# A change to a kernel

A Trainium2 kernel in raw Bass. Each change is traced through the code before it is run; then its result is given, and at the end why.

## The inputs

From the reference program:

~~~python
kernel_name = 'mk_audio_tower_d1_tok_audfeat4096_r4_a85da6'
~~~

The reference program's inputs, by name, type and shape:

~~~text
x: float32 [32, 750, 320]
L0_tok_w1: float32 [1024, 2560]
L0_tok_w2: float32 [1024, 512]
L0_tok_ln_pre_w: float32 [2560]
L0_tok_ln_post_w: float32 [1024]
L0_attn_wq_a: float32 [256, 1024]
L0_attn_q_a_ln_w: float32 [256]
L0_attn_wq_b: float32 [4096, 256]
L0_attn_wkv_a: float32 [128, 1024]
L0_attn_kv_a_ln_w: float32 [64]
L0_attn_wkv_b: float32 [6144, 64]
L0_attn_wo: float32 [1024, 4096]
L0_ffn_base_W: float32 [1024, 1024]
L0_ffn_base_b: float32 [1024]
L0_ffn_router_W: float32 [15, 1024]
L0_ffn_router_b: float32 [15]
L0_ffn_A: float32 [8, 16, 1024]
L0_ffn_B: float32 [8, 1024, 16]
L0_ffn_expert_map: int32 [15]
~~~

## The kernel

This version passes the check below. Parts that the changes do not touch are left out, as marked.

~~~python
import math
from contextlib import ExitStack
import numpy as np
import concourse.bass as bass
from concourse import mybir
F32 = mybir.dt.float32
F32R = mybir.dt.float32r
BF16 = mybir.dt.bfloat16
I32 = mybir.dt.int32
ALU = mybir.AluOpType
ACT = mybir.ActivationFunctionType
AX = mybir.AxisListType
P = 128
BATCH, SEQ = 32, 94
TOK = BATCH * SEQ
TILES = -(-TOK // P)
TOKP = TILES * P
DIN = 2560
KIN = DIN // P
HID = 512
DM = 1024
# ... lines 22 to 24 left out
PAIRS = NH // 2
# ... lines 26 to 29 left out
NR = 2 * EXP - 1
RMS_EPS, LN_EPS = 1e-6, 1e-5
SCALE = float((NOPE + RO) ** -0.5 * (0.1 * math.log(128.0) + 1.0) ** 2)
KCH = 5
NCH = KIN // KCH
SPARE = 1
MASKED = -1.0e30
def stage(k, m, d, unroll, n):
    place = (m - d) % unroll
    body = k + (m - d - place) // unroll
    item = body * unroll + place
    if isinstance(k, int) and not 0 <= item < n:
        return None
    return item, place, body
def first(item, n):
    return isinstance(item, int) and item < n
def run_steps(eng, n, depth, unroll, body, last=0):
    peel = -(-(depth + 2) // unroll)
    for k in range(peel):
        for m in range(unroll):
            body(k, m)
    with eng.Fori(peel, n // unroll - last) as k:
        for m in range(unroll):
            body(k, m)
    for k in range(n // unroll - last, n // unroll):
        for m in range(unroll):
            body(k, m)
    for s in range(n, n + depth):
        body(s // unroll, s % unroll)
class Link:
    def __init__(self, eng, sem, per_step):
        self.eng, self.sem, self.per_step = eng, sem, per_step
        self.base, self.n = 0, 0
    def step(self, number):
        self.base, self.n = number * self.per_step, 0
# ... lines 65 to 79 left out
def inv_sqrt(nc, link, v, w, y, t):
    vi, yi = v.bitcast(I32), y.bitcast(I32)
    nc.vector.tensor_scalar(w, v, -0.5, None, ALU.mult)
    link(nc.vector.tensor_scalar(yi, vi, 1, None, ALU.arith_shift_right))
    link(nc.vector.tensor_scalar(yi, yi, -1, 0x5F3759DF, ALU.mult, ALU.add))
    for _ in range(3):
        newton(nc, link, w, y, t)
INV_SQRT_LINKS = 8
class Memory:
    whole = None
    def __init__(self, nc, ctx, name):
        self.nc, self.ctx, self.name = nc, ctx, name
    def sb(self, name, shape, dt=F32):
        return self.ctx.enter_context(self.nc.sbuf_tensor(f"{self.name}_{name}", shape, dt))
    def ps(self, name, shape, dt=F32):
        return self.ctx.enter_context(self.nc.psum_tensor(f"{self.name}_{name}", shape, dt))
    def sem(self, name):
        return self.ctx.enter_context(self.nc.semaphore(f"{self.name}_{name}"))
    def stored(self, name, n):
        return [Memory.whole.enter_context(self.nc.semaphore(f"{self.name}_{name}{i}")) for i in range(n)]
    def sems(self, name, n):
        return [self.sem(f"{name}{i}") for i in range(n)]
class Splitter:
    RING = 4
    MOST = 8
    def __init__(self, nc):
        self.nc = nc
        mem = Memory(nc, Memory.whole, "split")
        self.loaded = mem.sems("loaded", self.MOST)
        self.hi_done = mem.sem("hi_done")
        self.lo_done = mem.sem("lo_done")
        self.loads = [0] * self.MOST
        self.done = 0
    def pieces(self, raw, sources):
        part = WeightPieces()
        part.of, part.raw, part.sources = self, raw, sources
        part.before, part.loads, part.ring = self.done, list(self.loads), len(raw)
        self.done += len(sources)
        assert part.before % self.RING == 0
        for n in range(len(sources)):
            self.loads[n % len(raw)] += 16
        return part
class WeightPieces:
    def into(self, parts):
        self.parts = parts
    def load(self, sp, n):
        split = self.before + n - self.ring + 1
        if split > 0:
            sp.wait_ge(self.of.lo_done, split)
        sp.dma_start(self.at(n), self.sources[n]).then_inc(self.of.loaded[n % self.ring], 16)
    def at(self, n):
        return self.raw[n % self.ring][:, 0:self.sources[n].shape[-1]]
    def split_hi(self, act, n):
        hi, _, factor = self.parts[n]
        r = self.ring
        act.wait_ge(self.of.loaded[n % r], self.loads[n % r] + 16 * (n // r + 1))
        by = {} if factor is None else {"scale": factor}
        self.of.nc.scalar.activation(hi, self.at(n), ACT.Copy, **by).then_inc(self.of.hi_done, 1)
    def split_lo(self, dve, n):
        hi, lo, factor = self.parts[n]
        nc = self.of.nc
        dve.wait_ge(self.of.hi_done, self.before + n + 1)
        if factor is None:
            ins = nc.vector.tensor_tensor(lo, self.at(n), hi, ALU.subtract)
        else:
            ins = nc.vector.scalar_tensor_tensor(lo, self.at(n), factor, hi, ALU.mult, ALU.subtract)
        ins.then_inc(self.of.lo_done, 1)
    def wait(self, eng, n):
        eng.wait_ge(self.of.lo_done, self.before + n + 1)
def three_pass(nc, outs, xhi, xlo, his, los, start, stop, onto=False):
    for x, ws, a, b in ((xlo, his, start, False), (xhi, los, False, False), (xhi, his, False, stop)):
# ... lines 151 to 322 stand in the diff
        mem = Memory(nc, ctx, "down")
        w2_hi = mem.sb("w2_hi", [P, 4, DM], F32R)
        w2_lo = mem.sb("w2_lo", [P, 4, DM], F32R)
        wa_hi = mem.sb("wa_hi", [P, KM, W], F32R)
        wa_lo = mem.sb("wa_lo", [P, KM, W], F32R)
        post = mem.sb("post", [P, DM])
        kvw = mem.sb("kvw", [P, KR])
        g_raw = [mem.sb(f"g_raw{i}", [P, 4, P]) for i in range(2)]
        g_hi = [mem.sb(f"g_hi{i}", [P, 4, P], F32R) for i in range(2)]
        g_lo = [mem.sb(f"g_lo{i}", [P, 4, P], F32R) for i in range(2)]
        junk = mem.sb("junk", [P, DM], BF16)
# ... lines 334 to 368 left out
        g_in = mem.sems("g_in", 2)
# ... lines 370 to 375 left out
        r_done = mem.sem("r_done")
# ... lines 377 to 388 left out
        turns_in = mem.sems("turns_in", 2)
# ... lines 390 to 395 left out
        fold_in = mem.sems("fold_in", 2)
# ... lines 397 to 402 left out
        link_sem = mem.sem("link")
        block = ctx.enter_context(nc.Block())
        D_Y, D_X, D_A, D_Q = 1, 3, 3, 4
        DEPTH = 4
# ... lines 407 to 418 left out
        @block.sync
        def _(sp):
            def body(k, m):
                s = stage(k, m, 0, U, TILES)
                if s is not None:
# ... lines 424 to 430 stand in the diff
                            if n == Splitter.RING - 1:
                                for dst, name in ((post, "post_ln"), (kvw, "kv_ln"), (qln, "q_ln")):
                                    sp.dma_start(dst[:], d[name]).then_inc(const_in, 16)
                s = stage(k, m, D_A, U, TILES)
                if s is not None:
# ... lines 436 to 440 left out
                if s is not None:
# ... lines 442 to 444 left out
                    for dst, name in ((wqn, "wq_nope"), (wk, "wk"), (wqp, "wq_rope"), (wv, "wv")):
                        sp.dma_start(dst[b][:], d[name][p]).then_inc(fold_in[b], 16)
                    if first(p, 1):
                        ws.wait(sp, NW - 1)
# ... lines 449 to 452 left out
        def _(pool):
            nc.gpsimd.memset(eps[:], RMS_EPS).then_inc(eps_set, 1)
            pool.wait_ge(const_in, 48)
            def body(k, m):
                s = fold(k, m)
                if s is not None:
# ... lines 459 to 462 left out
                    nc.gpsimd.tensor_tensor(wq_out[b][:, :, P:2 * P], wqp[b][:], qln[:].unsqueeze(2).broadcast_to((P, 2, P)),
                                            ALU.mult).then_inc(rope_out, 1)
                s1 = stage(k, m, D_Y, U, TILES)
# ... lines 466 to 469 left out
                if s is not None:
# ... lines 471 to 473 left out
                    pool.dma_start(d["wq_pair"][p], wq_out[b][:]).then_inc(wq_stored[b], 16)
                s = stage(k, m, D_A, U, TILES)
                if s is not None:
# ... lines 477 to 488 left out
                    for one in range(2):
                        out, x, sines = pairs[0][:, :, one], pairs[1][:, :, 1 - one], pairs[2][:, :, one]
                        last = nc.gpsimd.tensor_tensor(out, x, sines, ALU.mult)
# ... lines 492 to 507 left out
        def _(act):
# ... lines 509 to 515 left out
            def body(k, m):
# ... lines 517 to 535 left out
                if f is not None:
# ... lines 537 to 542 left out
                    for c in range(2):
                        last = nc.scalar.activation(wq_out[b][:, c, 0:P], ps_f[:, P * c:P * c + P], ACT.Copy,
                                                    scale=qln[:, c:c + 1])
                    last.then_inc(f_out, 1)
                s = stage(k, m, D_Y, U, TILES)
                if s is not None:
# ... lines 549 to 556 left out
                    nc.scalar.activation(junk[:], ps_y[:], ACT.Square, scale=DM ** -0.5,
                                         accum_out=ms[b][:, 0:1]).then_inc(ysq_done, 1)
# ... lines 559 to 676 left out
            def step(k, m):
                link.step(k * U + m)
                body(k, m)
                link.fill()
# ... lines 681 to 772 left out
        mem = Memory(nc, ctx, "attn")
# ... lines 774 to 779 left out
        w_raw = [mem.sb(f"w_raw{i}", [P, 2, 2 * P]) for i in range(2)]
        w_hi = [mem.sb(f"w_hi{i}", [P, 2, 2 * P], F32R) for i in range(2)]
        w_lo = [mem.sb(f"w_lo{i}", [P, 2, 2 * P], F32R) for i in range(2)]
# ... lines 783 to 795 left out
        zero = mem.sb("zero", [P, PAIRS, TOKP - TOK])
# ... lines 797 to 799 left out
        ps_t = mem.ps("ps_t", [P, 2, 512])
        ps_o = mem.ps("ps_o", [P, 512])
        ps_v = [ps_s[:, 0, :], ps_s[:, 1, :], ps_t[:, 0, :], ps_t[:, 1, :]]
        w_in = mem.sems("w_in", 2)
# ... lines 804 to 830 left out
        block = ctx.enter_context(nc.Block())
# ... lines 832 to 834 left out
        DEPTH = D_O
# ... lines 836 to 1092 left out
        mem = Memory(nc, ctx, "out")
        w_hi = mem.sb("w_hi", [P, PAIRS, DM], F32R)
        w_lo = mem.sb("w_lo", [P, PAIRS, DM], F32R)
        wvo.into([(w_hi[:, n, :], w_lo[:, n, :], None) for n in range(PAIRS)])
        raw = [mem.sb(f"raw{c}", [P, CH, P]) for c in range(NC)]
        x_hi = [mem.sb(f"x_hi{c}", [P, CH, P], F32R) for c in range(NC)]
        x_lo = [mem.sb(f"x_lo{c}", [P, CH, P], F32R) for c in range(NC)]
        y = [mem.sb(f"y{i}", [P, DM]) for i in range(2)]
        h = [mem.sb(f"h{i}", [P, DM]) for i in range(2)]
        ps_h = [mem.ps(f"ps_h{i}", [P, DM]) for i in range(2)]
        raw_in = mem.sems("raw_in", NC)
        y_in = mem.sems("y_in", 2)
        hi_done = mem.sem("hi_done")
        lo_done = mem.sem("lo_done")
        x_used = mem.sem("x_used")
        h_done = mem.sem("h_done")
        h_stored = mem.sems("h_stored", 2)
        block = ctx.enter_context(nc.Block())
        DEPTH = 1
        @block.sync
        def _(sp):
            def body(k, m):
                s = stage(k, m, 0, 2, TILES)
                if s is not None:
                    load(s)
                s = stage(k, m, 1, 2, TILES)
                if s is not None:
                    t, b, kb = s
                    sp.wait_ge(h_done, t + 1)
                    sp.dma_start(d["h"][t], h[b][:]).then_inc(h_stored[b], 16)
# ... lines 1123 to 1205 left out
def ffn(nc, d, wf, h, h_in, ident):
    with ExitStack() as ctx:
        mem = Memory(nc, ctx, "ffn")
        w_hi = mem.sb("w_hi", [P, KM, FW], F32R)
        w_lo = mem.sb("w_lo", [P, KM, FW], F32R)
# ... lines 1211 to 1220 left out
        place = mem.sb("place", [P, EXP, NR])
# ... lines 1222 to 1230 left out
        pr = mem.sb("pr", [P, NR])
# ... lines 1232 to 1259 left out
        link_sem = mem.sem("link")
        table_sem = mem.sem("table")
        block = ctx.enter_context(nc.Block())
        D_X, D_M, D_L = 1, 2, 3
        DEPTH = 4
# ... lines 1265 to 1294 left out
        def _(pool):
            pool.wait_ge(bias_in, 16)
            def body(k, m):
                s = stage(k, m, 0, U, TILES)
                if s is not None:
                    t, u, kb = s
                    pool.wait_ge(h_in[u % 3], 16 * nth(kb, u, 3))
                    if not first(t, 3):
                        pool.wait_ge(o_done, t - 2)
                    nc.gpsimd.tensor_tensor(res[u % 3][:], h[u % 3][:], bias[:], ALU.add).then_inc(res_done, 1)
            run_steps(pool, TILES, DEPTH, U, body)
# ... lines 1306 to 1337 left out
        def _(dve):
# ... lines 1339 to 1419 left out
            def step(k, m):
                link.step(k * U + m)
                body(k, m)
                link.fill()
            run_steps(dve, TILES, DEPTH, U, step)
        @block.tensor
        def _(pe):
# ... lines 1427 to 1451 left out
            def body(k, m):
# ... lines 1453 to 1462 left out
                sl = stage(k, m, D_L, U, TILES)
                if sl is not None:
# ... lines 1465 to 1468 left out
                    nc.tensor.transpose(ps_x[0][:, 0, :], hw[:], ident[:]).then_inc(hw_turned, 1)
                if s is not None:
                    base(s, range(4, 7))
                if sl is not None:
                    t, u, kb = sl
                    pe.wait_ge(hlo_done, t + 1)
                    if first(t, 1):
                        wf.wait(pe, KM)
# ... lines 1477 to 1482 left out
                    base(s, range(7, KM))
            run_steps(pe, TILES, DEPTH, U, body)
def build(nc, d):
    with ExitStack() as ctx:
        Memory.whole = ctx
# ... lines 1488 to 1494 stand in the diff
            mem = Memory(nc, kept, "kept")
            qn_hi = mem.sb("qn_hi", [P, 2, TOKP], F32R)
            qn_lo = mem.sb("qn_lo", [P, 2, TOKP], F32R)
            k_t = mem.sb("k_t", [P, TOKP])
            tok_down(nc, d, split, ring, ident, qn_hi, qn_lo, k_t)
            wvo = split.pieces(ring, [d["wvo"][:, n, :] for n in range(PAIRS)])
# ... lines 1501 to 1503 left out
        h_in = shared.sems("h_in", 3)
# ... lines 1505 to 1524 left out
def kernel(x, L0_tok_w1, L0_tok_w2, L0_tok_ln_pre_w, L0_tok_ln_post_w, L0_attn_wq_a, L0_attn_q_a_ln_w,
           L0_attn_wq_b, L0_attn_wkv_a, L0_attn_kv_a_ln_w, L0_attn_wkv_b, L0_attn_wo, L0_ffn_base_W,
           L0_ffn_base_b, L0_ffn_router_W, L0_ffn_router_b, L0_ffn_A, L0_ffn_B, L0_ffn_expert_map):
    import concourse.bacc as bacc
    from concourse.bass_utils import run_bass_kernel_spmd
    f32 = np.float32
    rows = np.zeros((BATCH, SEQ * 8, 320), f32)
# ... lines 1532 to 1539 stand in the diff
    wq_rope = wq_rope.reshape(PAIRS, 2 * RO, 2, P).transpose(0, 3, 2, 1)
    wo = np.asarray(L0_attn_wo).T.reshape(PAIRS, 2, VD, DM).transpose(0, 2, 1, 3)
    wf = np.zeros((DM, FW), f32)
    wf[:, :DM] = np.asarray(L0_ffn_base_W).T
    wf[:, DM:DM + ER] = np.asarray(L0_ffn_A).reshape(ER, DM).T
    wf[:, DM + ER:DM + ER + NR] = np.asarray(L0_ffn_router_W).T
    cos, sin = rope_tables()
    q, key = np.arange(SEQ)[:, None], np.arange(SEQ)[None, :]
    mask = np.zeros((P, SEQ), f32)
    mask[:SEQ] = np.where(key <= q, 0.0, MASKED)
    i, j = np.arange(NR)[:, None], np.arange(NR)[None, :]
    def on_all(a):
# ... lines 1552 to 1559 stand in the diff
        "post_ln": on_all(L0_tok_ln_post_w),
        "wa": blocks(np.concatenate([np.asarray(L0_attn_wq_a).T, np.asarray(L0_attn_wkv_a).T], axis=1)),
        "q_ln": np.asarray(L0_attn_q_a_ln_w).reshape(2, P).T,
        "kv_ln": on_all(L0_attn_kv_a_ln_w),
        "wq_nope": wq_b[:, :, :NOPE].reshape(PAIRS, P, QR),
# ... lines 1565 to 1577 left out
        "ident": np.eye(P, dtype=f32),
        "lower": on_all((j < i).astype(f32)),
        "numbers": on_all(np.tile(np.arange(EXP, dtype=f32)[:, None], (1, NR))),
    }
    arrays = {n: np.ascontiguousarray(a) for n, a in arrays.items()}
# ... lines 1583 to 1589 stand in the diff
    build(nc, d)
    r = run_bass_kernel_spmd(nc, [arrays], core_ids=[0])
    return r.results[0]["out"].reshape(TOKP, DM)[:TOK].reshape(BATCH, SEQ, DM)
~~~

## The check

Each version is built for the chip and then run in the instruction-level simulator with its race detector on. The run must end, and the outputs must be finite and agree with the reference within bounds. A version can fail by a data race, a semaphore race, a deadlock, NaN or inf, wrong values, a read of memory that it has not written, or a refusal by the build. The simulator fills memory that was never written with NaN and refuses most reads of bytes that still belong to an earlier tile.

## Change 1, to the kernel above

~~~diff
--- before.py
+++ after.py
@@ -151,172 +151,469 @@
         for o, w in zip(outs, ws):
             last = nc.tensor.matmul(o, x, w, start=a, stop=b, skip_group_check=onto)
     return last
-def tok_up(nc, d, split, ident):
+TOKC = [(0, 502), (502, 502), (1004, 502), (1506, 502), (2008, 500), (2508, 500)]
+SUB = 126
+def inv_sqrt_wide(nc, link, v, w, y, t):
+    vi, yi = v.bitcast(I32), y.bitcast(I32)
+    nc.vector.tensor_scalar(w, v, -0.5, None, ALU.mult)
+    link(nc.vector.tensor_scalar(yi, vi, 1, None, ALU.arith_shift_right))
+    link(nc.vector.tensor_scalar(yi, yi, -1, 0x5F3759DF, ALU.mult, ALU.add))
+    for _ in range(3):
+        link(nc.vector.tensor_tensor(t, y, y, ALU.mult))
+        link(nc.vector.tensor_tensor(t, t, w, ALU.mult))
+        link(nc.vector.scalar_tensor_tensor(y, t, 1.5, y, ALU.add, ALU.mult))
+class Product:
+    def __init__(self, a, b, into, minus_a=False, minus_b=False):
+        self.a, self.b, self.into = a, b, into
+        self.op_a = ALU.subtract if minus_a else ALU.add
+        self.op_b = ALU.subtract if minus_b else ALU.add
+LOW, HIGH = 0, 1
+SET, NEG, ADD, SUB_, FROM = "set", "neg", "add", "sub", "from"
+SEVEN = [
+    Product([(0, 0)], [(0, 1), (1, 1)], [(0, 1, SET)], minus_b=True),
+    Product([(1, 0), (1, 1)], [(0, 0)], [(1, 0, SET), (1, 1, FROM)]),
+    Product([(0, 0), (0, 1)], [(1, 1)], [(0, 1, ADD), (0, 0, NEG)]),
+    Product([(1, 1)], [(1, 0), (0, 0)], [(1, 0, ADD), (0, 0, ADD)], minus_b=True),
+    Product([(0, 0), (1, 1)], [(0, 0), (1, 1)], [(0, 0, ADD), (1, 1, ADD)]),
+    Product([(1, 0), (0, 0)], [(0, 0), (0, 1)], [(1, 1, ADD)], minus_a=True),
+    Product([(0, 1), (1, 1)], [(1, 0), (1, 1)], [(0, 0, ADD)], minus_a=True),
+]
+class Slots:
+    def __init__(self, n):
+        self.n, self.at = n, []
+    def take(self, owner):
+        self.at.append(owner)
+        return len(self.at) - 1
+    def slot(self, k):
+        return k % self.n
+    def uses(self, k):
+        return k // self.n + 1
+    def before(self, k):
+        return self.at[k - self.n] if k >= self.n else None
+def tok_up(nc, d, ident):
+    KH = KIN // 2
+    PAIR = 3
+    NI = len(SEVEN)
+    STEPS = NI * PAIR * KH
+    MB = 4
+    W = 502
+    NS, NT, NR, NWR = KH + 2, 5, 6, 3
     with ExitStack() as ctx:
         mem = Memory(nc, ctx, "up")
-        w_hi = mem.sb("w_hi", [P, KIN, 2 * HID], F32R)
-        w_lo = mem.sb("w_lo", [P, KIN, 2 * HID], F32R)
-        CW = KCH * P
-        raw = [mem.sb(f"raw{c}", [P, KCH, P]) for c in range(NCH)]
-        x_hi = [mem.sb(f"x_hi{c}", [P, KCH, P], F32R) for c in range(NCH)]
-        x_lo = [mem.sb(f"x_lo{c}", [P, KCH, P], F32R) for c in range(NCH)]
-        xs = [mem.sb(f"xs{i}", [P, CW]) for i in range(2)]
-        junk = mem.sb("junk", [P, CW], BF16)
-        ssq = mem.sb("ssq", [P, NCH])
-        r = [mem.sb(f"r{i}", [P, 1]) for i in range(2)]
-        var = mem.sb("var", [P, 3])
-        sil = [mem.sb(f"sil{i}", [P, HID]) for i in range(2)]
-        g = sil
-        gt = [mem.sb(f"gt{i}", [P, HID]) for i in range(2)]
+        c_t = mem.sb("c_t", [P, 2 * MB, TOK])
+        s_hi = [mem.sb(f"s_hi{i}", [P, HID], F32R) for i in range(NS)]
+        s_lo = [mem.sb(f"s_lo{i}", [P, HID], F32R) for i in range(NS)]
+        t_hi = [mem.sb(f"t_hi{i}", [P, W], F32R) for i in range(NT)]
+        t_lo = [mem.sb(f"t_lo{i}", [P, W], F32R) for i in range(NT)]
+        raw = [mem.sb(f"raw{i}", [P, W]) for i in range(NR)]
+        both = [mem.sb(f"both{i}", [P, W]) for i in range(2)]
+        w_raw = [mem.sb(f"w_raw{i}", [P, HID]) for i in range(NWR)]
+        w_one = mem.sb("w_one", [P, HID])
+        w_sum = mem.sb("w_sum", [P, HID])
+        ssq = mem.sb("ssq", [P, TOK])
+        sq = [mem.sb(f"sq{i}", [P, 4 * SUB]) for i in range(2)]
         fac = mem.sb("fac", [P, KIN])
-        spare = [mem.sb(f"spare{i}", [P, HID]) for i in range(SPARE)]
-        halves = [(n, slice(a, a + HID)) for n in range(KIN) for a in (0, HID)]
-        w1 = split.pieces([*sil, *gt, *spare], [d["w1"][:, n, a] for n, a in halves])
-        w1.into([(w_hi[:, n, a], w_lo[:, n, a], fac[:, n:n + 1]) for n, a in halves])
-        PER = 2 * KCH
-        ps_h = [mem.ps(f"ps_h{i}", [P, 2 * HID]) for i in range(2)]
-        ps_t = [mem.ps(f"ps_t{i}", [P, HID]) for i in range(2)]
-        raw_in = mem.sems("raw_in", NCH)
-        xs_in = mem.sems("xs_in", 2)
+        ones = mem.sb("ones", [P, P])
+        zero = mem.sb("zero", [P, 4, TOKP - TOK])
+        r = mem.sb("r", [P, 24])
+        var = mem.sb("var", [P, 3, 24])
+        ps = [[mem.ps(f"ps{i}_{m}", [P, 512]) for m in range(MB)] for i in range(2)]
+        raw_in = mem.sems("raw_in", NR)
+        w_in = mem.sems("w_in", NWR)
+        fac_in = mem.sem("fac_in")
+        ident_in = mem.sem("ident_in")
+        ones_set = mem.sem("ones_set")
+        zero_set = mem.sem("zero_set")
+        both_done = mem.sem("both_done")
         hi_done = mem.sem("hi_done")
         lo_done = mem.sem("lo_done")
-        x_used = mem.sem("x_used")
         sq_done = mem.sem("sq_done")
-        r_done = mem.sem("r_done")
-        sil_done = mem.sem("sil_done")
+        sq_added = mem.sem("sq_added")
+        sq_pooled = mem.sem("sq_pooled")
+        one_done = mem.sem("one_done")
+        sum_done = mem.sem("sum_done")
+        s_hi_done = mem.sem("s_hi_done")
+        s_lo_done = mem.sem("s_lo_done")
+        used = mem.sem("used")
+        taken = mem.sem("taken")
+        stat_made = mem.sem("stat_made")
+        stat_taken = mem.sem("stat_taken")
+        diag_done = mem.sem("diag_done")
+        rate_made = mem.sem("rate_made")
+        rate_taken = mem.sem("rate_taken")
+        gate_scaled = mem.sem("gate_scaled")
+        silu_done = mem.sem("silu_done")
+        rate_done = mem.sem("rate_done")
         g_done = mem.sem("g_done")
-        t_done = mem.sem("t_done")
-        gt_done = mem.sem("gt_done")
-        gt_stored = mem.sems("gt_stored", 2)
+        g_stored = mem.sem("g_stored")
         link_sem = mem.sem("link")
-        fac_in = mem.sem("fac_in")
-        ident_in = mem.sem("ident_in")
         block = ctx.enter_context(nc.Block())
-        DEPTH = 1
+        def place(s):
+            return s // (PAIR * KH), (s // KH) % PAIR, s % KH
+        def cols(pr, half):
+            a, w = TOKC[2 * pr + half]
+            return slice(a, a + w)
+        def width(pr):
+            return TOKC[2 * pr][1]
+        def is_sum(s):
+            return len(SEVEN[place(s)[0]].b) == 2
+        sums = [s for s in range(STEPS) if is_sum(s)]
+        nth_sum = {s: n for n, s in enumerate(sums)}
+        squared = [s for s in range(STEPS) if place(s)[0] < 4]
+        first_in = [s for s in squared if place(s)[2] == 0 and place(s)[0] < 2]
+        adders = [s for s in squared if s not in first_in]
+        by_dve = [s for s in adders if is_sum(s)]
+        by_pool = [s for s in adders if not is_sum(s)]
+        sq_of = {s: n % 2 for n, s in enumerate(adders)}
+        raws = Slots(NR)
+        x_of = {s: [raws.take(s) for _ in SEVEN[place(s)[0]].b] for s in range(STEPS)}
+        w_slots = Slots(NWR)
+        w_of = {q: [w_slots.take(q) for _ in SEVEN[q // KH].a] for q in range(NI * KH)}
+        w_sums = [q for q in range(NI * KH) if len(SEVEN[q // KH].a) == 2]
+        nth_w_sum = {q: n for n, q in enumerate(w_sums)}
+        def weights_at(s):
+            i, pr, kk = place(s)
+            out = []
+            if i == 0 and pr == 0 and kk + 1 < KH:
+                out.append(kk + 1)
+            if i + 1 < NI:
+                if pr == 1 and kk in (2, 6):
+                    out.append((i + 1) * KH + (kk - 2) // 4)
+                if pr == 2 and kk >= 4:
+                    out.append((i + 1) * KH + kk - 2)
+            if i > 0 and pr == 0 and kk < 2:
+                out.append(i * KH + KH - 2 + kk)
+            return out
+        last_of = {}
+        for g in range(NI * PAIR):
+            for mh, nh, how in SEVEN[g // PAIR].into:
+                last_of[(g % PAIR, mh, nh)] = g
+        def group(i, pr):
+            return i * PAIR + pr
+        STAT_AT = group(4, 1)
+        RATE_AT = {group(4, 2): (0, 1), group(5, 0): (2, 3), group(5, 1): (4, 5)}
+        GATE_FIRST, GATE_LAST, VALUE = {}, {}, {}
+        for pr in range(PAIR):
+            GATE_FIRST[KH * group(5, pr + 1) + 0] = 2 * pr
+            GATE_LAST[KH * group(5, pr + 1) + 4] = 2 * pr
+            GATE_FIRST[KH * group(5, pr + 2) + 1] = 2 * pr + 1
+            GATE_LAST[KH * group(5, pr + 2) + 5] = 2 * pr + 1
+            VALUE[KH * group(5, pr + 2) + 8] = 2 * pr + 1
+            if pr < 2:
+                VALUE[KH * group(6, pr + 1) + 9] = 2 * pr
+        gates = sorted(GATE_FIRST, key=lambda s: s)
+        nth_gate = {GATE_FIRST[s]: n for n, s in enumerate(gates)}
+        lasts = sorted(GATE_LAST)
+        nth_last = {GATE_LAST[s]: n for n, s in enumerate(lasts)}
+        values = sorted(VALUE)
+        nth_value = {VALUE[s]: n for n, s in enumerate(values)}
+        STORE = {s + 8: VALUE[s] for s in values}
+        def rate(c):
+            a, w = TOKC[c]
+            return ssq[:, a:a + w].unsqueeze(1).broadcast_to((P, MB, w))
+        def half(c, mh):
+            a, w = TOKC[c]
+            return c_t[:, MB * mh:MB * mh + MB, a:a + w]
         @block.sync
         def _(sp):
-            def body(k, m):
-                s = stage(k, m, 0, 2, TILES)
-                if s is not None:
-                    load(s[0])
-                s = stage(k, m, 1, 2, TILES)
-                if s is not None:
-                    t, b, _ = s
-                    sp.wait_ge(gt_done, t + 1)
-                    sp.dma_start(d["g_t"][t], gt[b][:]).then_inc(gt_stored[b], 16)
-            def load(t):
-                for c in range(NCH):
-                    if not first(t, 1):
-                        sp.wait_ge(lo_done, 4 * t + (c - 3))
-                    sp.dma_start(raw[c][:], d["x_t"][t, :, KCH * c:KCH * c + KCH, :]).then_inc(raw_in[c], 16)
-                    if first(t, 1) and c == 0:
-                        sp.dma_start(fac[:], d["pre_ln"]).then_inc(fac_in, 16)
-                        sp.dma_start(ident[:], d["ident"]).then_inc(ident_in, 16)
-                    if not (first(t, 1) and c < 2):
-                        sp.wait_ge(sq_done, 4 * t + (c - 1))
-                    if first(t, 1):
-                        for n in range(PER * c, PER * c + PER):
-                            w1.load(sp, n)
-                    sp.dma_start(xs[c % 2][:], d["x_rows"][t, :, CW * c:CW * c + CW]).then_inc(xs_in[c % 2], 16)
-            run_steps(sp, TILES, DEPTH, 2, body)
-            for b in range(2):
-                sp.wait_ge(gt_stored[b], 16 * TILES // 2)
+            def load_weights(q):
+                p, kk = SEVEN[q // KH], q % KH
+                for k, (mh, kh) in zip(w_of[q], p.a):
+                    old = w_slots.before(k)
+                    if old is not None:
+                        sp.wait_ge(s_lo_done, old + 1)
+                    sp.dma_start(w_raw[w_slots.slot(k)][:],
+                                 d["w1"][:, KH * kh + kk, HID * mh:HID * mh + HID]).then_inc(w_in[w_slots.slot(k)], 16)
+            def load_x(s):
+                i, pr, kk = place(s)
+                for k, (kh, nh) in zip(x_of[s], SEVEN[i].b):
+                    old = raws.before(k)
+                    if old is not None:
+                        if is_sum(old):
+                            sp.wait_ge(both_done, nth_sum[old] + 1)
+                        else:
+                            sp.wait_ge(lo_done, old + 1)
+                        if old in squared:
+                            sp.wait_ge(sq_done, squared.index(old) + 1)
+                    sp.dma_start(raw[raws.slot(k)][:, 0:width(pr)],
+                                 d["x_f"][:, KH * kh + kk, cols(pr, nh)]).then_inc(raw_in[raws.slot(k)], 16)
+            def store(c):
+                a, w = TOKC[c]
+                sp.wait_ge(g_done, nth_value[c] + 1)
+                sp.dma_start(d["g_t"][:, :, a:a + w], half(c, LOW)).then_inc(g_stored, 16)
+            sp.dma_start(fac[:], d["pre_ln"]).then_inc(fac_in, 16)
+            load_weights(0)
+            for s in range(STEPS):
+                load_x(s)
+                if s == 1:
+                    sp.dma_start(ident[:], d["ident"]).then_inc(ident_in, 16)
+                for q in weights_at(s):
+                    load_weights(q)
+                if s in STORE:
+                    store(STORE[s])
+            for s in sorted(STORE):
+                if s >= STEPS:
+                    store(STORE[s])
+            sp.wait_ge(zero_set, 1)
+            sp.dma_start(d["g_t"][:, :, TOK:TOKP], zero[:]).then_inc(g_stored, 16)
+            a, w = TOKC[4]
+            for m in range(MB):
+                sp.wait_ge(g_done, len(values) + m + 1)
+                sp.dma_start(d["g_t"][:, m, a:a + w], c_t[:, m, a:a + w]).then_inc(g_stored, 16)
+            sp.wait_ge(g_stored, 16 * (len(values) + 1 + MB))
+        @block.gpsimd
+        def _(pool):
+            nc.gpsimd.memset(ones[:], 1.0).then_inc(ones_set, 1)
+            nc.gpsimd.memset(zero[:], 0.0).then_inc(zero_set, 1)
+            for s in range(STEPS):
+                i, pr, kk = place(s)
+                w = width(pr)
+                if is_sum(s):
+                    n = nth_sum[s]
+                    for k in x_of[s]:
+                        pool.wait_ge(raw_in[raws.slot(k)], 16 * raws.uses(k))
+                    if n >= 2:
+                        pool.wait_ge(lo_done, sums[n - 2] + 1)
+                    a, b = (raw[raws.slot(k)][:, 0:w] for k in x_of[s])
+                    nc.gpsimd.tensor_tensor(both[n % 2][:, 0:w], a, b, SEVEN[i].op_b).then_inc(both_done, 1)
+                if s in by_pool:
+                    nh = SEVEN[i].b[0][1]
+                    n = by_pool.index(s)
+                    pool.wait_ge(sq_done, squared.index(s) + 1)
+                    if n > 0:
+                        pool.wait_ge(sq_pooled, n)
+                    if i == 2:
+                        pool.wait_ge(sq_added, sum(1 for x in by_dve if place(x)[0] == 0))
+                    acc = ssq[:, cols(pr, nh)]
+                    nc.gpsimd.tensor_tensor(acc, acc, sq[sq_of[s]][:, 0:w], ALU.add).then_inc(sq_pooled, 1)
         @block.scalar
         def _(act):
             act.wait_ge(fac_in, 16)
-            def body(k, m):
-                s = stage(k, m, 0, 2, TILES)
-                if s is not None:
-                    t, b, _ = s
-                    for c in range(NCH):
-                        act.wait_ge(raw_in[c], 16 * t + 16)
-                        if not first(t, 1):
-                            act.wait_ge(x_used, 4 * t + (c - 3))
-                        nc.scalar.activation(x_hi[c][:], raw[c][:], ACT.Copy).then_inc(hi_done, 1)
-                        if first(t, 1):
-                            for n in range(PER * c, PER * c + PER):
-                                w1.split_hi(act, n)
-                        if c == 0 and not first(t, 1):
-                            act.wait_ge(r_done, t)
-                        act.wait_ge(xs_in[c % 2], 32 * t + 16 * (c // 2) + 16)
-                        if not (first(t, 1) and c == 0):
-                            act.wait_ge(sq_done, 4 * t + c)
-                        nc.scalar.activation(junk[:], xs[c % 2][:], ACT.Square,
-                                             accum_out=ssq[:, c:c + 1]).then_inc(sq_done, 1)
-                s = stage(k, m, 1, 2, TILES)
-                if s is not None:
-                    t, b, kb = s
-                    act.wait_ge(x_used, 4 * t + 4)
-                    act.wait_ge(r_done, t + 1)
-                    if not first(t, 2):
-                        act.wait_ge(t_done, t - 1)
-                    nc.scalar.activation(sil[b][:], ps_h[b][:, HID:2 * HID], ACT.Silu,
-                                         scale=r[b][:, 0:1]).then_inc(sil_done, 1)
-                    act.wait_ge(t_done, t + 1)
-                    if not first(t, 2):
-                        act.wait_ge(gt_stored[b], 16 * kb)
-                    nc.scalar.activation(gt[b][:], ps_t[b][:], ACT.Copy).then_inc(gt_done, 1)
-            run_steps(act, TILES, DEPTH, 2, body)
+            def first_piece(q):
+                p, kk = SEVEN[q // KH], q % KH
+                k = w_of[q][-1]
+                mh, kh = p.a[-1]
+                act.wait_ge(w_in[w_slots.slot(k)], 16 * w_slots.uses(k))
+                if len(p.a) == 1:
+                    dst, sem = s_hi[q % NS], s_hi_done
+                    free_slot(q)
+                else:
+                    dst, sem = w_one, one_done
+                    n = nth_w_sum[q]
+                    if n > 0:
+                        act.wait_ge(sum_done, n)
+                at = KH * kh + kk
+                nc.scalar.activation(dst[:], w_raw[w_slots.slot(k)][:], ACT.Copy, scale=fac[:, at:at + 1]).then_inc(sem, 1)
+            def free_slot(q):
+                if q >= NS:
+                    i, kk = (q - NS) // KH, (q - NS) % KH
+                    act.wait_ge(used, KH * group(i, 2) + kk + 1)
+            def second_piece(q):
+                if len(SEVEN[q // KH].a) == 2:
+                    act.wait_ge(sum_done, nth_w_sum[q] + 1)
+                    free_slot(q)
+                    nc.scalar.activation(s_hi[q % NS][:], w_sum[:], ACT.Copy).then_inc(s_hi_done, 1)
+            first_piece(0)
+            for s in range(STEPS):
+                i, pr, kk = place(s)
+                w = width(pr)
+                if s > 0:
+                    for q in weights_at(s - 1):
+                        second_piece(q)
+                if is_sum(s):
+                    act.wait_ge(both_done, nth_sum[s] + 1)
+                    src = both[nth_sum[s] % 2][:, 0:w]
+                else:
+                    k = x_of[s][0]
+                    act.wait_ge(raw_in[raws.slot(k)], 16 * raws.uses(k))
+                    src = raw[raws.slot(k)][:, 0:w]
+                if s >= NT:
+                    act.wait_ge(used, s - NT + 1)
+                nc.scalar.activation(t_hi[s % NT][:, 0:w], src, ACT.Copy).then_inc(hi_done, 1)
+                if s in squared:
+                    nh = SEVEN[i].b[0][1]
+                    k = x_of[s][0]
+                    act.wait_ge(raw_in[raws.slot(k)], 16 * raws.uses(k))
+                    if s in first_in:
+                        dst = ssq[:, cols(pr, nh)]
+                    else:
+                        dst = sq[sq_of[s]][:, 0:w]
+                        if adders.index(s) >= 2:
+                            old = adders[adders.index(s) - 2]
+                            if old in by_dve:
+                                act.wait_ge(sq_added, by_dve.index(old) + 1)
+                            else:
+                                act.wait_ge(sq_pooled, by_pool.index(old) + 1)
+                    nc.scalar.activation(dst, raw[raws.slot(k)][:, 0:w], ACT.Square).then_inc(sq_done, 1)
+                for q in weights_at(s):
+                    first_piece(q)
+                g = s // KH
+                if g in RATE_AT and kk == 4:
+                    for n, c in enumerate(RATE_AT[g]):
+                        a, wc = TOKC[c]
+                        act.wait_ge(rate_made, c + 1)
+                        bank = ps[g % 2][2 + n]
+                        nc.scalar.activation(ssq[:, a:a + 3 * SUB], bank[:, 0:3 * SUB], ACT.Copy).then_inc(rate_taken, 1)
+                        nc.scalar.activation(ssq[:, a + 3 * SUB:a + wc], bank[:, 7 * SUB - wc:4 * SUB],
+                                             ACT.Copy).then_inc(rate_taken, 1)
+                if s - 2 in GATE_FIRST:
+                    c = GATE_FIRST[s - 2]
+                    act.wait_ge(gate_scaled, nth_gate[c] + 1)
+                    nc.scalar.activation(half(c, HIGH), half(c, HIGH), ACT.Silu).then_inc(silu_done, 1)
         @block.vector
         def _(dve):
-            link = Link(dve, link_sem, INV_SQRT_LINKS + 2)
+            link = Link(dve, link_sem, 12)
             dve.wait_ge(fac_in, 16)
-            def body(k, m):
-                s = stage(k, m, 0, 2, TILES)
-                if s is not None:
-                    t, b, _ = s
-                    link.step(t)
-                    for c in range(NCH):
-                        dve.wait_ge(hi_done, 4 * t + c + 1)
-                        nc.vector.tensor_tensor(x_lo[c][:], raw[c][:], x_hi[c][:], ALU.subtract).then_inc(lo_done, 1)
-                        if first(t, 1):
-                            for n in range(PER * c, PER * c + PER):
-                                w1.split_lo(dve, n)
-                s1 = stage(k, m, 1, 2, TILES)
-                if s1 is not None:
-                    t, b, _ = s1
-                    dve.wait_ge(sil_done, t + 1)
-                    nc.vector.scalar_tensor_tensor(g[b][:], ps_h[b][:, 0:HID], r[b][:, 0:1], sil[b][:],
-                                                   ALU.mult, ALU.mult).then_inc(g_done, 1)
-                if s is not None:
-                    t, b, _ = s
-                    dve.wait_ge(sq_done, 4 * t + 4)
-                    link(nc.vector.reduce_sum(var[:, 0:1], ssq[:], AX.X))
-                    link(nc.vector.tensor_scalar(var[:, 0:1], var[:, 0:1], 1.0 / DIN, RMS_EPS, ALU.mult, ALU.add))
-                    inv_sqrt(nc, link, var[:, 0:1], var[:, 1:2], r[b][:], var[:, 2:3])
+            dve.wait_ge(ident_in, 16)
+            def weights_lo(q):
+                p, kk = SEVEN[q // KH], q % KH
+                dve.wait_ge(s_hi_done, q + 1)
+                if len(p.a) == 1:
+                    k = w_of[q][0]
+                    at = KH * p.a[0][1] + kk
+                    ins = nc.vector.scalar_tensor_tensor(s_lo[q % NS][:], w_raw[w_slots.slot(k)][:], fac[:, at:at + 1],
+                                                         s_hi[q % NS][:], ALU.mult, ALU.subtract)
+                else:
+                    ins = nc.vector.tensor_tensor(s_lo[q % NS][:], w_sum[:], s_hi[q % NS][:], ALU.subtract)
+                ins.then_inc(s_lo_done, 1)
+            def weights_sum(q):
+                p, kk = SEVEN[q // KH], q % KH
+                if len(p.a) == 2:
+                    k = w_of[q][0]
+                    at = KH * p.a[0][1] + kk
+                    dve.wait_ge(w_in[w_slots.slot(k)], 16 * w_slots.uses(k))
+                    dve.wait_ge(one_done, nth_w_sum[q] + 1)
+                    dve.wait_ge(s_lo_done, q)
+                    nc.vector.scalar_tensor_tensor(w_sum[:], w_raw[w_slots.slot(k)][:], fac[:, at:at + 1], w_one[:],
+                                                   ALU.mult, p.op_a).then_inc(sum_done, 1)
+            def take(g, m):
+                i, pr = g // PAIR, g % PAIR
+                w = width(pr)
+                dve.wait_ge(used, KH * g + KH)
+                src = ps[g % 2][m][:, 0:w]
+                for mh, nh, how in SEVEN[i].into:
+                    c = c_t[:, MB * mh + m, cols(pr, nh)]
+                    if how != SET and how != NEG:
+                        dve.wait_ge(taken, 4 * (g - PAIR) + m + 1)
+                    if how == SET:
+                        ins = nc.vector.tensor_copy(c, src)
+                    elif how == NEG:
+                        ins = nc.vector.tensor_scalar(c, src, -1.0, None, ALU.mult)
+                    elif how == FROM:
+                        ins = nc.vector.tensor_tensor(c, c_t[:, MB * 0 + m, cols(pr, nh)], src, ALU.subtract)
+                    else:
+                        ins = nc.vector.tensor_tensor(c, c, src, ALU.add)
+                ins.then_inc(taken, 1)
+            def diagonal(c):
+                if c >= 2:
+                    dve.wait_ge(rate_made, c - 1)
+                nc.vector.tensor_tensor(sq[c % 2][0:SUB, :].rearrange("p (j n) -> p j n", j=4),
+                                        ident[0:SUB, 0:SUB].unsqueeze(1).broadcast_to((SUB, 4, SUB)),
+                                        r[0:SUB, 4 * c:4 * c + 4].unsqueeze(2).broadcast_to((SUB, 4, SUB)),
+                                        ALU.mult).then_inc(diag_done, 1)
+            weights_lo(0)
+            for s in range(STEPS):
+                i, pr, kk = place(s)
+                w = width(pr)
+                g = s // KH
+                if s > 0:
+                    for q in weights_at(s - 1):
+                        weights_lo(q)
+                dve.wait_ge(hi_done, s + 1)
+                if is_sum(s):
+                    src = both[nth_sum[s] % 2][:, 0:w]
+                else:
+                    src = raw[raws.slot(x_of[s][0])][:, 0:w]
+                nc.vector.tensor_tensor(t_lo[s % NT][:, 0:w], src, t_hi[s % NT][:, 0:w], ALU.subtract).then_inc(lo_done, 1)
+                if s in by_dve:
+                    n = by_dve.index(s)
+                    nh = SEVEN[i].b[0][1]
+                    dve.wait_ge(sq_done, squared.index(s) + 1)
+                    if n > 0:
+                        dve.wait_ge(sq_added, n)
+                    if i == 3:
+                        dve.wait_ge(sq_pooled, sum(1 for x in by_pool if place(x)[0] == 1))
+                    acc = ssq[:, cols(pr, nh)]
+                    nc.vector.tensor_tensor(acc, acc, sq[sq_of[s]][:, 0:w], ALU.add).then_inc(sq_added, 1)
+                for q in weights_at(s):
+                    weights_sum(q)
+                if g > 0 and 5 <= kk < 5 + MB:
+                    take(g - 1, kk - 5)
+                if g == STAT_AT and kk == 4:
+                    dve.wait_ge(stat_made, 1)
+                    link.step(0)
+                    link(nc.vector.tensor_scalar(var[0:SUB, 0, :], ps[g % 2][3][0:SUB, 0:24], 1.0 / DIN, RMS_EPS, ALU.mult,
+                                                 ALU.add))
+                    dve.sem_inc(stat_taken, 1)
+                    inv_sqrt_wide(nc, link, var[0:SUB, 0, :], var[0:SUB, 1, :], r[0:SUB, :], var[0:SUB, 2, :])
                     link.fill()
-                    dve.sem_inc(r_done, 1)
-            run_steps(dve, TILES, DEPTH, 2, body)
+                    for c in range(2):
+                        diagonal(c)
+                if g in (group(4, 2), group(5, 0)) and kk == 9:
+                    for c in RATE_AT[g + 1]:
+                        diagonal(c)
+                if s in GATE_FIRST:
+                    c = GATE_FIRST[s]
+                    dve.wait_ge(rate_taken, 2 * c + 2)
+                    dve.wait_ge(taken, 4 * last_of[(c // 2, HIGH, c % 2)] + 4)
+                    nc.vector.tensor_tensor(half(c, HIGH), half(c, HIGH), rate(c), ALU.mult).then_inc(gate_scaled, 1)
+                if s in GATE_LAST:
+                    c = GATE_LAST[s]
+                    dve.wait_ge(silu_done, nth_gate[c] + 1)
+                    nc.vector.tensor_tensor(half(c, HIGH), half(c, HIGH), rate(c), ALU.mult).then_inc(rate_done, 1)
+                if s in VALUE:
+                    c = VALUE[s]
+                    dve.wait_ge(rate_done, nth_last[c] + 1)
+                    dve.wait_ge(taken, 4 * last_of[(c // 2, LOW, c % 2)] + 4)
+                    nc.vector.tensor_tensor(half(c, LOW), half(c, LOW), half(c, HIGH), ALU.mult).then_inc(g_done, 1)
+            g = NI * PAIR
+            a, w = TOKC[4]
+            for m in range(MB):
+                take(g - 1, m)
+                dve.wait_ge(taken, 4 * (g - 1) + m + 1)
+                nc.vector.tensor_tensor(c_t[:, m, a:a + w], c_t[:, m, a:a + w], c_t[:, MB + m, a:a + w],
+                                        ALU.mult).then_inc(g_done, 1)
         @block.tensor
         def _(pe):
-            pe.wait_ge(ident_in, 16)
-            def body(k, m):
-                s = stage(k, m, 0, 2, TILES)
-                s1 = stage(k, m, 1, 2, TILES)
-                for c in range(NCH):
-                    if s is not None:
-                        t, b, _ = s
-                        if c == 0 and not first(t, 2):
-                            pe.wait_ge(g_done, t - 1)
-                        pe.wait_ge(lo_done, 4 * t + c + 1)
-                        outs = [ps_h[b][:, 0:HID], ps_h[b][:, HID:2 * HID]]
-                        for j in range(KCH):
-                            n = KCH * c + j
-                            if first(t, 1):
-                                w1.wait(pe, 2 * n + 1)
-                            last = three_pass(nc, outs, x_hi[c][:, j, :], x_lo[c][:, j, :],
-                                              [w_hi[:, n, 0:HID], w_hi[:, n, HID:2 * HID]],
-                                              [w_lo[:, n, 0:HID], w_lo[:, n, HID:2 * HID]], n == 0, n == KIN - 1)
-                        last.then_inc(x_used, 1)
-                    if c == 0 and s1 is not None:
-                        t, b, _ = s1
-                        pe.wait_ge(g_done, t + 1)
-                        if not first(t, 2):
-                            pe.wait_ge(gt_done, t - 1)
-                        for j in range(HID // P):
-                            last = nc.tensor.transpose(ps_t[b][:, P * j:P * j + P], g[b][:, P * j:P * j + P], ident[:])
-                        last.then_inc(t_done, 1)
-            run_steps(pe, TILES, DEPTH, 2, body)
+            pe.wait_ge(ones_set, 1)
+            for s in range(STEPS):
+                i, pr, kk = place(s)
+                w = width(pr)
+                g = s // KH
+                q = KH * i + kk
+                if g == STAT_AT and kk == 0:
+                    pe.wait_ge(taken, 4 * (g - 2) + 4)
+                    pe.wait_ge(sq_added, len(by_dve))
+                    pe.wait_ge(sq_pooled, len(by_pool))
+                    for c, (a, wc) in enumerate(TOKC):
+                        for j in range(4):
+                            at = a + (SUB * j if j < 3 else wc - SUB)
+                            last = nc.tensor.matmul(ps[g % 2][3][0:SUB, 4 * c + j:4 * c + j + 1], ssq[:, at:at + SUB],
+                                                    ones[:, 0:1], start=True, stop=True)
+                    last.then_inc(stat_made, 1)
+                if g in RATE_AT and kk == 0:
+                    pe.wait_ge(taken, 4 * (g - 2) + 4)
+                    for n, c in enumerate(RATE_AT[g]):
+                        pe.wait_ge(diag_done, c + 1)
+                        nc.tensor.matmul(ps[g % 2][2 + n][:, 0:4 * SUB], ones[0:SUB, :], sq[c % 2][0:SUB, :],
+                                         start=True, stop=True).then_inc(rate_made, 1)
+                pe.wait_ge(lo_done, s + 1)
+                if pr == 0:
+                    pe.wait_ge(s_lo_done, q + 1)
+                th, tl = t_hi[s % NT][:, 0:w], t_lo[s % NT][:, 0:w]
+                for m in range(MB):
+                    if kk == 0 and g >= 2:
+                        pe.wait_ge(taken, 4 * (g - 2) + m + 1)
+                    if kk == 0 and g == STAT_AT and m == 3:
+                        pe.wait_ge(stat_taken, 1)
+                    if kk == 0 and g in RATE_AT and m >= 2:
+                        pe.wait_ge(rate_taken, 2 * RATE_AT[g][m - 2] + 2)
+                    o = ps[g % 2][m][:, 0:w]
+                    sh, sl = (x[q % NS][:, P * m:P * m + P] for x in (s_hi, s_lo))
+                    nc.tensor.matmul(o, sh, tl, start=(kk == 0), stop=False)
+                    nc.tensor.matmul(o, sl, th, start=False, stop=False)
+                    last = nc.tensor.matmul(o, sh, th, start=False, stop=(kk == KH - 1))
+                last.then_inc(used, 1)
 def tok_down(nc, d, split, ring, ident, qn_hi, qn_lo, k_t):
     W = QR + KR + RO
     with ExitStack() as ctx:
@@ -424,7 +721,7 @@
                     t, u, kb = s
                     if not first(t, 2):
                         sp.wait_ge(glo_done, t - 1)
-                    sp.dma_start(g_raw[u % 2][:], d["g_t"][t].rearrange("p (j c) -> p j c", j=4)).then_inc(g_in[u % 2], 16)
+                    sp.dma_start(g_raw[u % 2][:], d["g_t"][:, :, bass.ts(t, P)]).then_inc(g_in[u % 2], 16)
                     if first(t, 1):
                         for n in range(NW):
                             ws.load(sp, n)
@@ -1488,7 +1785,7 @@
         mem = Memory(nc, ctx, "all")
         ident = mem.sb("ident", [P, P])
         split = Splitter(nc)
-        tok_up(nc, d, split, ident)
+        tok_up(nc, d, ident)
         shared = Memory(nc, ctx, "shared")
         ring = [shared.sb(f"ring{i}", [P, FW]) for i in range(split.RING)]
         with ExitStack() as kept:
@@ -1532,8 +1829,7 @@
     rows[:, :750] = np.asarray(x)
     flat = np.zeros((TOKP, DIN), f32)
     flat[:TOK] = rows.reshape(TOK, DIN)
-    x_rows = flat.reshape(TILES, P, DIN)
-    x_t = x_rows.reshape(TILES, P, KIN, P).transpose(0, 3, 2, 1)
+    x_f = flat[:TOK].reshape(TOK, KIN, P).transpose(2, 1, 0)
     wq_b = np.asarray(L0_attn_wq_b).reshape(PAIRS, 2, NOPE + RO, QR)
     wkv_b = np.asarray(L0_attn_wkv_b).reshape(PAIRS, 2, NOPE + VD, KR)
     wq_rope = wq_b[:, ::-1, NOPE:, :]
@@ -1552,8 +1848,7 @@
         return np.broadcast_to(np.asarray(a)[None], (P, *np.asarray(a).shape))
     turns = np.stack([a[:RO, np.arange(TOKP) % SEQ].T for a in (cos, sin)], axis=1).reshape(TILES, P, 2, RO)
     arrays = {
-        "x_rows": x_rows,
-        "x_t": x_t,
+        "x_f": x_f,
         "w1": blocks(np.asarray(L0_tok_w1).T),
         "pre_ln": np.asarray(L0_tok_ln_pre_w).reshape(KIN, P).T,
         "w2": blocks(np.asarray(L0_tok_w2).T),
@@ -1583,7 +1878,7 @@
     nc = bacc.Bacc("TRN2", target_bir_lowering=False, num_devices=1)
     d = {n: nc.dram_tensor(n, a.shape, mybir.dt.from_np(a.dtype), kind="ExternalInput").ap()
          for n, a in arrays.items()}
-    for n, shape in (("wq_pair", (PAIRS, P, 2, 2 * P)), ("wvo", (P, PAIRS, DM)), ("g_t", (TILES, P, HID)),
+    for n, shape in (("wq_pair", (PAIRS, P, 2, 2 * P)), ("wvo", (P, PAIRS, DM)), ("g_t", (P, 4, TOKP)),
                      ("y", (TILES, P, DM)), ("o_t", (P, PAIRS, TOKP)), ("h", (TILES, P, DM))):
         d[n] = nc.dram_tensor(n, shape, F32, kind="Internal").ap()
     d["out"] = nc.dram_tensor("out", (TILES, P, DM), F32, kind="ExternalOutput").ap()
~~~

### Trace

1. The hunks, in order.
 - `three_pass` is followed by new helpers: `TOKC`, `SUB = 126`, `inv_sqrt_wide`, `Product`, the `SEVEN` table and `Slots`.
 - `tok_up` is rewritten. It is unrolled over STEPS = 7·3·10 = 210, with new SBUF tiles, eight PSUM tiles `ps[2][4]` and about 40 semaphores. GpSimd gains sums and square accumulation.
 - `tok_down` loads `g_t` by `d["g_t"][:, :, bass.ts(t, P)]`.
 - The `split` argument goes. `x_f` replaces `x_rows` and `x_t`. `g_t` becomes (P, 4, TOKP).

2. Algebra. With Mi the products, M0 = A00(B01−B11), M1 = (A10+A11)B00, M2 = (A00+A01)B11, M3 = A11(B10−B00), M4 = (A00+A11)(B00+B11), M5 = (A10−A00)(B00+B01), M6 = (A01−A11)(B10+B11).
 - The `into` lists give C01 = M0+M2, C10 = M1+M3, C00 = −M2+M3+M4+M6, C11 = (M0−M1)+M4+M5.
 - `FROM` reads C01 at product 1, when it holds only M0. That is Strassen's form.
 - For the signs, `w_one` is `a[-1]` and the sum is `a[0] op w_one`, so M5 is A10−A00. Correct.

3. Space, in bytes per partition.
 - `c_t` 8·3008·4 = 96256; `s_hi` and `s_lo` 24·2048 = 49152; `t` 10·2008 = 20080; `raw` 12048; `both` 4016.
 - `w_raw` 6144; `w_one` and `w_sum` 4096; `ssq` 12032; `sq` 4032.
 - `fac` 80, `ones` 512, `zero` 1024, `r` 96, `var` 288, `ident` 512.
 - Total 210368, against about 208 KiB (the Trainium skill's SBUF page). About 2,400 bytes remain, and padding of odd sizes costs at most a few hundred. It fits.
 - PSUM is eight tiles of 2 KiB, exactly eight banks.

4. Input slots. Does a reload overwrite live bytes or confuse `raw_in`?
 - A sum step uses two of six slots, so the old owner is about s−3. The load waits on `both_done`, and on `sq_done` if squared. A non-sum waits on `lo_done`.
 - Pool (sums) or act (plain steps, squares) has passed its wait before those increments. Each slot has its own semaphore.
 - `both[n % 2]` is rewritten after `lo_done` of sum n−2, which follows act's read. Closed.

5. Weights. `weights_at` gives one q per step: 1 to 9 in the first pass, later offsets 0, 1 at pr 1, 2..7 at pr 2, 8, 9 at the next pr 0.
 - `w_raw` has three slots. A two-piece q behind another two-piece q needs the pieces of q−1 and q−2 freed by `s_lo_done`. With sp at step s, q−1 finishes at the start of dve's step s, which needs nothing that sp loads later.
 - `w_sum` is rewritten after `s_lo_done` q, past act's read. `w_one` waits on `sum_done`.
 - `free_slot` for q = 52 needs `used` ≥ 141, q−12 being 40.

6. Could that `used` wait deadlock against the rate stage?
 - In group 14 the PE halts in step 140 at m = 2 on `rate_taken`, which act increments at kk = 4, after `first_piece(52)`.
 - Product 5 has two `a` terms, so `first_piece` writes `w_one` and never calls `free_slot`. The `used` ≥ 141 wait is in `second_piece` at step 145, after the copies.
 - act's `t_hi` at step 144 needs `used` ≥ 140, which is step 139. Groups 15 and 16 load no weights at kk = 4. Closed, with no slack.

7. Statistics. Group 13 writes `ps[1][3]` after `taken` ≥ 48, from `take(11)` in group 12.
 - dve reads it at kk = 4. Step 134 needs `used` ≥ 130, so NT = 5 just permits it. `m == 3` waits on `stat_taken`, so no bank is shared.
 - Links: 1 + 2 + 9 = 12, matching `Link(..., 12)`. `Link`'s body is left out.
 - `diagonal` rewrites `sq`. Pool's last reads precede `stat_made`, for which the PE waited on `sq_pooled`.

8. Rate layout. The four column blocks start at 0, 126, 252 and wc−126.
 - The bank then holds 504 columns, and act copies 378 plus `bank[882 - wc:504]`, i.e. 124 for 502 or 122 for 500. That skips the overlap.
 - The operands use rows 0:126, all written by `r` and `ident`.
 - Diagonals 2, 3 run in group 14 at kk 9 after `rate_made` 1 and 2; 4, 5 in group 15. `rate_made` is already there.

9. Squares. First `b` terms are B01, B00, B11, B10, so each input block is squared once.
 - Columns nh 1 go dve (i = 0) then Pool (i = 2), waiting on 27 `sq_added`. Columns nh 0 go Pool (i = 1) then dve (i = 3), waiting on 27 `sq_pooled`.
 - Same-engine adds wait on their own predecessor. act reuses `sq` only after the adder two back.

10. Gates. First: s = 160, 170, 171, 180, 181, 191 for c = 0, 2, 1, 4, 3, 5; act follows two steps later in that order.
 - Last: 164, 174, 175, 184, 185, 195. Values: 178 c1, 188 c3, 198 c5, 199 c0, 209 c2.
 - c0's low half ends with group 18, taken in group 19 at kk 5..8, before 199. c5's high half ends with group 17, taken in 18, before 191.
 - Does the tail for c4 read its high half unordered on dve? `VALUE` at 198 waits on `rate_done` ≥ 6, above the 4 needed. Closed.

11. PSUM between groups. `take(g-1)` reads the other parity from the PE. The PE re-enters a bank after `taken` ≥ 4(g−2)+m+1, and rate and stat wait on all four. act's rate read of banks 2 and 3 is fenced by `rate_taken`. GpSimd has no PSUM operand, which the Trainium skill's PSUM page would forbid.

12. Stores. `g_done` counts 5 values and 4 tail pieces. sp's stores sit at 186, 196, 206, 207 and after the loop. `g_stored` is awaited at 16·10: five, one zero block, four.
 - The chunks total 4·502 + 2·500 = 3008, and `zero` fills 64 columns. `g_t[p, m, tok]` matches the old `(j c)` layout.
 - `Splitter` now starts at 0, still a multiple of RING.

13. Fresh operands. fp32r tiles are all written as F32R, widths 502 and 500 are even, and each VectorE op has at most one PSUM input. Strassen adds a little rounding on a three-pass product, which stays near fp32.

14. Forecast: no fault follows from any step. The riskiest access is act's rate read at kk = 4 with the PE halted; it is closed by `if len(p.a) == 1:` in `first_piece` and the `rate_taken` wait. Remaining doubt lies in the tight SBUF total and the accuracy bound.

Verdict before the run: it passes the check (chance of passing: 80 in 100).

### Result

The version passed the check. It also gave the right result on a Trainium2 chip.

## Why change 1 passed

A near version produced NaN or inf:

~~~text
NonfiniteError: g_t has 65536 nan elements, 100%
~~~

From that version to this one:

~~~diff
--- before.py
+++ after.py
@@ -299,5 +299,5 @@
             GATE_FIRST[KH * group(5, pr + 2) + 1] = 2 * pr + 1
             GATE_LAST[KH * group(5, pr + 2) + 5] = 2 * pr + 1
-            VALUE[KH * group(5, pr + 2) + 9] = 2 * pr + 1
+            VALUE[KH * group(5, pr + 2) + 8] = 2 * pr + 1
             if pr < 2:
                 VALUE[KH * group(6, pr + 1) + 9] = 2 * pr
~~~

The version holds because the five keys of `VALUE` differ. `VALUE[KH * group(5, pr + 2) + 8] = 2 * pr + 1` gives steps 178, 188 and 198 for chunks 1, 3 and 5. `VALUE[KH * group(6, pr + 1) + 9] = 2 * pr` gives 199 and 209 for chunks 0 and 2. Each therefore gets its final multiply, and `STORE` gives each its store. Chunk 4 goes through the tail.

With `+ 9`, the near version's odd chunks fall on 179, 189 and 199. At pr = 2, `VALUE[199] = 5` overwrites the `VALUE[199] = 0` set at pr = 0. Chunk 0 then has neither multiply nor store. `values` has four entries, and the `g_done` and `g_stored` waits are built from its length, so they still balance and nothing hangs.

Columns 0 to 501 of the Internal tensor `g_t` are never written. `tok_down` loads `d["g_t"][:, :, bass.ts(t, P)]`, which is 128·4·128 = 65536 elements, the message's count. "100%" fits a block wholly inside chunk 0: t = 0, 1 or 2, likely t = 0.

The deciding rule comes from the code: a repeated dict key replaces the earlier entry. NaN in unwritten memory is the check's fill. The near version on a chip: not run.

The trace in hindsight. The forecast was right. Step 10 decided it by listing five distinct value steps, "178 c1, 188 c3, 198 c5, 199 c0, 209 c2", and step 12 by counting five stores and chunk widths that sum to 3008. The gap of one between 198 and 199 was printed, but no step asked whether two keys could meet. Step 7 rested on the left-out body of `Link`, and said so. The pass settles for the simulator the doubts of step 14, the SBUF total and the accuracy bound; the chip run gave the right result too.

To carry over. When an unrolled schedule is kept in a dict keyed by computed step numbers, work out every key and check that none repeats, since waits counted from the dict's length will still balance when an entry is lost.
